# A change to a kernel

A Trainium2 kernel in raw Bass. Each change is traced through the code before it is run; then its result is given, and at the end why.

## The inputs

The reference program's inputs, by name, type and shape:

~~~text
L0_attn_hidden_states: float32 [4, 256, 256]
L0_attn_W_qkvz: float32 [256, 8192]
L0_attn_W_ba: float32 [256, 32]
L0_attn_conv_weight: float32 [6144, 4]
L0_attn_dt_bias: float32 [16]
L0_attn_A_log: float32 [16]
L0_attn_norm_weight: float32 [128]
L0_attn_W_out: float32 [2048, 256]
L0_ffn_W_up: float32 [1024, 256]
L0_ffn_W_gate: float32 [1024, 256]
L0_ffn_W_down: float32 [256, 1024]
~~~

## The kernel

This version passes the check below. Parts that the changes do not touch are left out, as marked.

~~~python
from contextlib import ExitStack
import concourse.bass as bass
from concourse import mybir
F32 = mybir.dt.float32
ALU = mybir.AluOpType
ACT = mybir.ActivationFunctionType
AX = mybir.AxisListType
P = 128
T, D = 1024, 256
KT = D // P
NH, DH = 16, 128
NU = T // P
SEG = 256
NP = NH // 2
NB16 = P // 16
E = 1024
ET = E // P
LN_EPS, L2_EPS, RMS_EPS, Q_EPS = 1e-5, 1e-6, 1e-6, 1e-8
K_, Q_, V_ = 0, 1, 2
W_COL = {K_: DH, Q_: 0, V_: 2 * DH}
CONV_S = {K_: 1, Q_: 0, V_: 2}
PREP = {}
for g in range(4):
    PREP["kT", g] = 2 * g
    PREP["qT", g] = 2 * g + 1
# ... lines 26 to 44 stand in the diff
def turn_of(phase, key):
    return (PREP if phase == "prep" else SOLVE)[key]
def bank_of(phase, key):
    return turn_of(phase, key) % 4
def filled_at(phase, n, key):
    return n * N_TURNS + ((0 if phase == "prep" else N_PREP) + turn_of(phase, key) + 1)
# ... lines 51 to 59 left out
    return phase, n, next(k for k, v in table.items() if v == t)
def tap_at(n, turn, tap):
    return n * 36 + (6 * (turn // 2) + 2 * tap + turn % 2 + 1)
def wait(eng, sem, value):
    if isinstance(value, int) and value <= 0:
        return
    eng.wait_ge(sem, value)
def m_blocks(lv):
    s = 16 << lv
    return [(a, a + s, a + s, a + 2 * s) for a in range(0, P, 2 * s)]
def x_blocks(lv):
    s = 16 << lv
    if s == 16:
# ... lines 73 to 79 stand in the diff
    wq_d = W_qkvz.rearrange("(k p) (n h c) -> n p k h c", p=P, n=NP, h=2)
    wout_d = W_out.rearrange("(n h p) d -> n p h d", n=NP, h=2)
# ... lines 82 to 85 left out
    with ExitStack() as ctx:
        def sb(name, shape):
            return ctx.enter_context(nc.sbuf_tensor(name, shape, F32))
        def sem(name):
            return ctx.enter_context(nc.semaphore(name))
        x_sb = sb("x_sb", [P, NU, D])
        xnT = sb("xnT", [P, KT, T])
# ... lines 93 to 96 left out
        ones = sb("ones", [P, P])
        w_qkv = sb("w_qkv", [P, KT, 2, 3 * DH])
        w_z = sb("w_z", [P, KT, 2, DH])
        w_conv = sb("w_conv", [P, 3, 2, 4])
# ... lines 101 to 105 left out
        conv = sb("conv", [P, 4, 512])
        chan = sb("chan", [P, 2, 3, T])
        decays = sb("decays", [P, 3, 2 * T])
        gcb = decays[:, 0, :].rearrange("p (h t) -> p h t", h=2)
        Wd = decays[:, 1, :].rearrange("p (u t) -> p u t", t=P)
        Wi = decays[:, 2, :].rearrange("p (u t) -> p u t", t=P)
        cols_all = sb("cols_all", [P, NH, 3, NU])
        cols = sb("cols", [P, 2, 3, NU])
        eg = sb("eg", [P, 2, 4, P])
        sq = sb("sq", [P, 4, 512])
        ss = sb("ss", [P, 16])
        sst = sb("sst", [P, 16])
        rt = sb("rt", [P, 16])
        rs = sb("rs", [P, 16])
        negc = sb("negc", [P, 16])
        fk = sb("fk", [P, 16])
        ssq = sb("ssq", [P, 16])
        qe = sb("qe", [P, 16])
        zs = sb("zs", [P, 16, P])
        kd = sb("kd", [P, 2, 4, P])
        kp = sb("kp", [P, 2, 4, P])
        qp = sb("qp", [P, 2, 4, P])
        vt = sb("vt", [P, 16, P])
        Lneg = sb("Lneg", [P, 16, P])
# ... lines 130 to 133 left out
        M = sb("M", [P, 16, P])
        X = sb("X", [P, 16, P])
        Y = sb("Y", [P, 16, P])
        ye = sb("ye", [P, 2, 4, P])
        yo = sb("yo", [P, 2, 4, P])
        S = sb("S", [P, 2, 4, P])
# ... lines 140 to 147 left out
        spare = sb("spare", [P, 1])
# ... lines 149 to 153 left out
        scale = sb("scale", [P, 3])
# ... lines 155 to 168 left out
        proj = [ctx.enter_context(nc.psum_tensor(f"proj{i}", [P, 512], F32)) for i in range(4)]
        work = [ctx.enter_context(nc.psum_tensor(f"work{i}", [P, 512], F32)) for i in range(4)]
        x_loaded, small_loaded, ffn_loaded = sem("x_loaded"), sem("small_loaded"), sem("ffn_loaded")
        wqkv_loaded, conv_loaded, wz_loaded, wo_loaded = (sem("wqkv_loaded"), sem("conv_loaded"),
                                                          sem("wz_loaded"), sem("wo_loaded"))
        gcb_loaded, cols_loaded = sem("gcb_loaded"), sem("cols_loaded")
        gc_stored, l_stored, l_loaded = sem("gc_stored"), sem("l_stored"), sem("l_loaded")
        x_stored, mx_loaded, out_stored = sem("x_stored"), sem("mx_loaded"), sem("out_stored")
        consts_step, consts_ready = sem("consts_step"), sem("consts_ready")
        ln_step, xn_ready, xnT_filled, xnT_ready = (sem("ln_step"), sem("xn_ready"), sem("xnT_filled"),
                                                    sem("xnT_ready"))
        ba_filled, rows_act, rows_dve, rows_ready = (sem("ba_filled"), sem("rows_act"), sem("rows_dve"),
                                                     sem("rows_ready"))
        colsT_filled, colsT_ready = sem("colsT_filled"), sem("colsT_ready")
        proj_filled, tap3_done, taps_done, silu_done = (sem("proj_filled"), sem("tap3_done"),
                                                        sem("taps_done"), sem("silu_done"))
# ... lines 185 to 192 stand in the diff
        ye_ready, s_ready, r_ready, yo_ready = sem("ye_ready"), sem("s_ready"), sem("r_ready"), sem("yo_ready")
# ... lines 194 to 200 stand in the diff
        asum_ready, total_filled, quant_step, digits_ready = (
            sem("asum_ready"), sem("total_filled"), sem("quant_step"), sem("digits_ready"))
        wT_filled, wT_ready = sem("wT_filled"), sem("wT_ready")
        x1_step, xn2_ready, xn2T_filled, xn2T_ready = (sem("x1_step"), sem("xn2_ready"),
# ... lines 205 to 208 left out
        def four(ap):
            return ap[:].rearrange("p (a b) -> p a b", a=4)
        def units(g):
            return slice(4 * g, 4 * g + 4)
# ... lines 213 to 216 left out
        def _(sp):
# ... lines 218 to 230 left out
            def load_qkv(n):
                constant_wait()
                wait(sp, proj_filled, n * 12)
                for k in range(KT):
                    sp.dma_start(w_qkv[:, k], pick(wq_d[:, :, k, :, 0:3 * DH], n)).then_inc(wqkv_loaded, 16)
                constant_wait()
# ... lines 237 to 249 stand in the diff
                    pair = cols_all[:, 2 * n:2 * n + 2]
                else:
                    rows = gc_d[bass.ds(n * 2, 2), :]
                    pair = cols_all[:, bass.ds(n * 2, 2)]
                sp.dma_start(gcb, rows.partition_broadcast(P)).then_inc(gcb_loaded, 16)
# ... lines 255 to 267 stand in the diff
                sp.wait_ge(mx_zeroed, n * 2)
                for i, t in enumerate((X, M)):
                    for b in range(NB16):
                        sp.dma_start(t[16 * b:16 * b + 16, :, 16 * b:16 * b + 16],
                                     blk_in_d[:, b, i].rearrange("u r c -> r u c")).then_inc(mx_loaded, 16)
            def load_wo(m, n):
                constant_wait()
                wait(sp, acc_done, m * 4)
                sp.dma_start(w_o[:], pick(wout_d, m)).then_inc(wo_loaded, 16)
            load_qkv(0)
            sp.wait_ge(rows_dve, 12)
# ... lines 279 to 297 stand in the diff
                sp.dma_start(raw[:, i].rearrange("p (t d) -> p t d", d=D),
# ... lines 299 to 306 left out
        def _(pool):
# ... lines 308 to 318 left out
            pool.memset(attn_out[:], 0.0).then_inc(consts_ready, 1)
            pool.wait_ge(consts_step, 7)
            select(ident, ident[:], 0, [[-1, P]], 1, ALU.not_equal, 1.0)
            select(strict, strict[:], 0, [[-1, P]], 1, ALU.is_gt, 0.0)
# ... lines 323 to 369 stand in the diff
                    read_by["gram", g, t] = [(l_ready, 8, 2 * g + t + 1)]
                for lv in range(3):
# ... lines 372 to 383 left out
            def bank(phase, n, key):
                earlier = before(phase, n, key)
                if earlier is not None:
# ... lines 387 to 408 stand in the diff
                    ps = bank("prep", n, (name, g))
                    for j in range(4):
                        u = 4 * (g % 2) + j
                        ins = pe.transpose(ps[:, j * P:(j + 1) * P], chan[:, g // 2, s, u * P:(u + 1) * P],
                                           ident[:])
                    ins.then_inc(work_filled, 1)
                for g in range(4):
                    turned("kT", K_, g)
                    turned("qT", Q_, g)
                for g in range(4):
                    for t in range(2):
                        ps = bank("prep", n, ("gram", g, t))
                        for j in range(2):
                            u = 4 * (g % 2) + 2 * t + j
                            ins = pe.matmul(ps[:, j * 2 * P:(j + 1) * 2 * P],
                                            chan[:, g // 2, K_, u * P:(u + 1) * P],
                                            chan[:, g // 2, K_:V_, u * P:(u + 1) * P], start=True, stop=True)
# ... lines 426 to 440 stand in the diff
                    ts = terms(j)
# ... lines 442 to 461 stand in the diff
                for h in range(2):
# ... lines 463 to 468 stand in the diff
                    product(m, ("o_even", h), lambda j: [(attnT[:, 8 * h + 2 * j, :], ye[:, h, j, :])])
# ... lines 470 to 504 left out
            for i in range(2):
                for t in range(2):
                    for k in range(KT):
# ... lines 508 to 514 stand in the diff
                for u in range(NU):
                    at = (i * NU + u) * NH
                    ins = pe.transpose(work[0][:, at:at + NH], rows[:, u * P:(u + 1) * P], ident[0:NH, 0:NH])
            ins.then_inc(colsT_filled, 1)
# ... lines 519 to 527 stand in the diff
            pe.matmul(proj[0][:, 0:3], ones[:], asum[:], start=True, stop=True).then_inc(total_filled, 1)
            pe.wait_ge(digits_ready, 3)
            for i in range(3):
                for q in range(4):
                    turn = 4 * i + q
# ... lines 533 to 575 left out
        def _(act):
# ... lines 577 to 647 stand in the diff
                    evict(("state", h), S[:, h], s_ready)
                def square(par, h):
                    name = ("o_even", "o_odd")[par]
                    x = 2 * par + h
                    ps = filled("solve", m, (name, h))
# ... lines 653 to 672 left out
                for par, name in enumerate(("oT_even", "oT_odd")):
                    for h in range(2):
                        x = 2 * par + h
                        ps = filled("solve", m, (name, h))
                        ins = act.activation(oT[x].rearrange("p (a b) -> p a b", a=4), ps, ACT.Copy,
                                             scale=nw[:, 0:1])
                        ins.then_inc(oT_ready, 1)
            def inverse_root(u0, u1, norm):
                act.wait_ge(var_ready, norm)
# ... lines 682 to 687 stand in the diff
                act.activation(xnT[:, i // 2, 512 * (i % 2):512 * (i % 2) + 512], proj[i][:],
                               ACT.Copy).then_inc(xnT_ready, 1)
# ... lines 690 to 692 left out
                               ACT.Sigmoid).then_inc(rows_act, 1)
# ... lines 694 to 699 stand in the diff
            act.wait_ge(rows_act, 6)
# ... lines 701 to 713 stand in the diff
            for i in range(3):
# ... lines 715 to 728 left out
            for i in range(2 * ET):
                act.wait_ge(up_filled, i + 1)
                if i >= 2:
# ... lines 732 to 737 stand in the diff
        def _(dve):
# ... lines 739 to 745 stand in the diff
                        turn = 2 * pair + i
                        d = tap + 1
                        if tap == 0:
                            dve.wait_ge(tap3_done, n * 12 + (turn + 1))
                        else:
                            dve.wait_ge(taps_done, tap_at(n, turn, tap - 1))
                        acc = conv[:, turn % 4, :].rearrange("p (b t) -> p b t", t=SEG)[:, :, d:]
                        src = proj[turn % 4][:].rearrange("p (b t) -> p b t", t=SEG)[:, :, 0:SEG - d]
# ... lines 754 to 807 stand in the diff
                        dve.tensor_tensor(Lneg[:, us, :], ps[:, :, 0:P], Wd[:, us, :], ALU.mult)
                        ins = dve.tensor_tensor(attnT[:, us, :], ps[:, :, P:2 * P], Wi[:, us, :], ALU.mult)
                        ins.then_inc(l_ready, 1)
# ... lines 811 to 829 left out
            def gated(m, par, h):
                x = 2 * par + h
                ps = four(filled("solve", m, (("o_even", "o_odd")[par], h)))
                dve.wait_ge(fac_ready, m * 2 + (par + 1))
                for j in range(4):
                    ins = dve.scalar_tensor_tensor(out=og[:, x, j, :], in0=ps[:, j, :],
                                                   scalar=fac[:, x, j:j + 1],
# ... lines 837 to 849 stand in the diff
                        u = 8 * h + 2 * j + 1
                        ins = dve.scalar_tensor_tensor(out=vt[:, u, :], in0=ps[:, j, :],
                                                       scalar=negc[:, u:u + 1], in1=vt[:, u, :],
# ... lines 853 to 859 stand in the diff
                            for h in range(2):
                                mean_square(m, p, h)
                            for h in range(2):
                                gated(m, p, h)
                    for t in range(2):
                        ps = filled("solve", m, (name, t))[:].rearrange("p (a b) -> p a b", a=2)
                        acc = attn_out[:, 4 * t + par:4 * t + 4:2, :]
                        wait(dve, acc_done, m * 4)
                        ins = dve.tensor_tensor(acc, ps, acc, ALU.add)
                        ins.then_inc(acc_done, 1)
# ... lines 870 to 904 left out
            dve.tensor_tensor(dif_r.rearrange("p (u t) -> p u t", t=P),
# ... lines 906 to 913 stand in the diff
                            ).then_inc(colsT_ready, 1)
# ... lines 915 to 928 stand in the diff
                              ALU.add).then_inc(quant_step, 1)
            dve.wait_ge(quant_step, 1)
            dve.tensor_scalar(half[:], scale[:], 0.5, None, ALU.mult).then_inc(quant_step, 1)
# ... lines 932 to 1008 left out
~~~

## The check

Each version is built for the chip and then run in the instruction-level simulator with its race detector on. The run must end, and the outputs must be finite and agree with the reference within bounds. A version can fail by a data race, a semaphore race, a deadlock, NaN or inf, wrong values, a read of memory that it has not written, or a refusal by the build. The simulator fills memory that was never written with NaN and refuses most reads of bytes that still belong to an earlier tile.

## Change 1, to the kernel above

~~~diff
--- before.py
+++ after.py
@@ -26,19 +26,28 @@
     PREP["gram", g, 0] = 8 + 2 * g
     PREP["gram", g, 1] = 9 + 2 * g
     PREP["vT", g] = 16 + g
-    PREP["z", g] = 20 + g
 SOLVE = {}
 for g in range(4):
+    SOLVE["z", g] = g
     for lv in range(2):
-        SOLVE["LM", lv, g] = 12 * lv + g
-        SOLVE["MY", lv, g] = 12 * lv + 4 + 2 * g
-        SOLVE["YX", lv, g] = 12 * lv + 5 + 2 * g
-    SOLVE["LM", 2, g] = 24 + g
-    SOLVE["MY", 2, g] = 28 + g
+        SOLVE["LM", lv, g] = 4 + 12 * lv + g
+        SOLVE["MY", lv, g] = 8 + 12 * lv + 2 * g
+        SOLVE["YX", lv, g] = 9 + 12 * lv + 2 * g
+    SOLVE["LM", 2, g] = 28 + g
+    SOLVE["MY", 2, g] = 32 + g
 for h in range(2):
-    for at, name in ((32, "y_even"), (34, "state"), (36, "kS"), (38, "o_even"), (40, "y_odd"),
-                     (42, "o_odd"), (44, "oT_even"), (46, "out_even"), (48, "oT_odd"), (50, "out_odd")):
+    for at, name in ((36, "y_even"), (38, "state"), (40, "kS"), (42, "o_even"), (44, "y_odd"),
+                     (46, "o_odd"), (48, "oT_even"), (50, "out_even"), (52, "oT_odd"), (54, "out_odd")):
         SOLVE[name, h] = at + h
+MIXED = [("proj", 0), ("z", 0), ("proj", 1), ("z", 1), ("silu", 0), ("proj", 2), ("z", 2), ("silu", 1), ("z", 3)]
+for lv in range(3):
+    MIXED += [("LM", lv, g) for g in range(4)]
+    MIXED += [("silu", lv + 2), ("proj", lv + 3)]
+    for g in range(4):
+        MIXED += [("MY", lv, g)] + ([("YX", lv, g)] if lv < 2 else [])
+        if lv < 2 and g % 2:
+            MIXED += [("abs", 2 * lv + g // 2)]
+MIXED += [("silu", 5), ("decay",)]
 N_PREP, N_SOLVE = len(PREP), len(SOLVE)
 N_TURNS = N_PREP + N_SOLVE
 assert N_PREP % 4 == 0 and N_SOLVE % 4 == 0
@@ -73,7 +82,7 @@
         return [(a, a + 32, a, a + 16) for a in range(0, P, 32)]
     return [(a + s, a + 2 * s, a, a + s) for a in range(0, P, 2 * s)]
 N_INV = 31
-N_PREP_STEP = 4 * 2
+N_PREP_STEP = 2 * 2
 def sandwich(nc, x, W_qkvz, W_ba, conv_w, dt_bias, A_log, norm_w, W_out, W_up, W_gate, W_down, out):
     x_t = x.rearrange("b s d -> (b s) d").rearrange("(u p) d -> p u d", p=P)
     out_t = out.rearrange("b s d -> (b s) d").rearrange("(u p) d -> p u d", p=P)
@@ -185,8 +194,8 @@
         work_filled = sem("work_filled")
         z_ready, eg_ready, abs_done, w_ready, sq_ready, sq_read = (
             sem("z_ready"), sem("eg_ready"), sem("abs_done"), sem("w_ready"), sem("sq_ready"), sem("sq_read"))
-        prep_step, negc_ready, kd_ready, masked, kq_ready, mx_zeroed = (
-            sem("prep_step"), sem("negc_ready"), sem("kd_ready"), sem("masked"), sem("kq_ready"),
+        prep_step, negc_ready, kd_ready, masked, scaled, kq_ready, mx_zeroed = (
+            sem("prep_step"), sem("negc_ready"), sem("kd_ready"), sem("masked"), sem("scaled"), sem("kq_ready"),
             sem("mx_zeroed"))
         l_ready, vt_ready, inv_step = sem("l_ready"), sem("vt_ready"), sem("inv_step")
         y_ready, m_ready, xj_ready = sem("y_ready"), sem("m_ready"), sem("xj_ready")
@@ -194,7 +203,7 @@
         sqo_ready, sqo_read, rms_ready, og_ready, oT_ready, acc_done = (
             sem("sqo_ready"), sem("sqo_read"), sem("rms_ready"), sem("og_ready"), sem("oT_ready"),
             sem("acc_done"))
-        fk_ready, spared = sem("fk_ready"), sem("spared")
+        fk_ready, qe_ready, spared = sem("fk_ready"), sem("qe_ready"), sem("spared")
         lnk_done, rs_ready, lno_done, fac_ready = (sem("lnk_done"), sem("rs_ready"), sem("lno_done"),
                                                    sem("fac_ready"))
         var_ready, lnv_done, rstd_ready = sem("var_ready"), sem("lnv_done"), sem("rstd_ready")
@@ -237,13 +246,13 @@
                 wait(sp, taps_done, n * 36)
                 for s in range(3):
                     sp.dma_start(w_conv[:, s], pick(conv_d[:, :, s], n)).then_inc(conv_loaded, 16)
-            def load_prep(n):
+            def load_z(n):
                 constant_wait()
                 wait(sp, z_ready, n * 4)
                 for k in range(KT):
                     sp.dma_start(w_z[:, k], pick(wq_d[:, :, k, :, 3 * DH:4 * DH], n)).then_inc(wz_loaded, 16)
+            def load_gates(n):
                 constant_wait()
-                wait(sp, w_ready, n * 4)
                 wait(sp, eg_ready, n * 2)
                 if isinstance(n, int):
                     rows = gc_d[2 * n:2 * n + 2, :]
@@ -255,13 +264,14 @@
                 constant_wait()
                 wait(sp, vt_ready, n * 4)
                 sp.dma_start(cols[:], pair).then_inc(cols_loaded, 16)
-            def blocks(m, n):
+            def blocks_out(m, n):
                 sp.wait_ge(l_ready, n * 8)
                 for b in range(NB16):
                     sp.dma_start(blk_out_d[:, b].rearrange("u r c -> r u c"),
                                  Lneg[16 * b:16 * b + 16, :, 16 * b:16 * b + 16]).then_inc(l_stored, 16)
                 sp.wait_ge(l_stored, n * (16 * NB16))
                 sp.dma_start(lb[:], blk_out_d.rearrange("u b r c -> (u b) r c")).then_inc(l_loaded, 16)
+            def blocks_in(m, n):
                 sp.wait_ge(inv_step, n * N_INV)
                 sp.dma_start(blk_in_d.rearrange("u b x r c -> (u b) x r c"), xm[:]).then_inc(x_stored, 16)
                 sp.wait_ge(x_stored, n * 16)
@@ -279,19 +289,23 @@
             sp.dma_start(gc_d, gc_r).then_inc(gc_stored, 16)
             sp.wait_ge(gc_stored, 16)
             sp.wait_ge(colsT_ready, 1)
-            load_prep(0)
+            load_gates(0)
+            load_z(0)
             load_qkv(1)
             def body(n, more):
-                load_prep(n)
+                blocks_out(n - 1, n)
+                load_gates(n)
+                blocks_in(n - 1, n)
                 load_wo(n - 1, n)
-                blocks(n - 1, n)
+                load_z(n)
                 if more:
                     load_qkv(n + 1)
             with sp.Fori(1, NP - 1) as n:
                 body(n, True)
             body(NP - 1, False)
+            blocks_out(NP - 1, NP)
+            blocks_in(NP - 1, NP)
             load_wo(NP - 1, NP)
-            blocks(NP - 1, NP)
             sp.wait_ge(l_ready, 8 * NP)
             sp.wait_ge(w_ready, 4 * NP)
             for i, w in enumerate((W_up, W_gate)):
@@ -323,47 +337,47 @@
             select(upper, upper[:], 0, [[1, P]], -1, ALU.is_ge, 0.0)
             select(Y, Y[:], 0, [[0, 16], [-1, P]], 1, ALU.not_equal, 1.0)
             select(xm, xm[:], 0, [[0, 2], [-1, 16], [1, 16]], 0, ALU.not_equal, 1.0)
-            def prepare(n, first):
-                if first:
-                    pool.wait_ge(consts_ready, 7)
-                    pool.memset(M[:], 0.0).then_inc(mx_zeroed, 1)
-                    pool.memset(X[:], 0.0).then_inc(mx_zeroed, 1)
-                else:
-                    pool.wait_ge(work_filled, filled_at("solve", n - 1, ("o_odd", 1)))
-                    pool.wait_ge(spared, n - 1)
-                    pool.tensor_tensor(spare[:], ones[:, 0:1], ones[:, 0:1], ALU.mult).then_inc(spared, 1)
-                    pool.memset(M[:], 0.0).then_inc(mx_zeroed, 1)
-                    pool.memset(X[:], 0.0).then_inc(mx_zeroed, 1)
+            def masks(n):
+                wait(pool, l_ready, n * 8)
                 for g in range(4):
-                    h = g // 2
                     pool.wait_ge(w_ready, n * 4 + (g + 1))
-                    wait(pool, l_ready, n * 8)
                     w4 = Wd[:, units(g), :]
                     pool.tensor_tensor(Wi[:, units(g), :], w4, upper[:].unsqueeze(1).broadcast_to([P, 4, P]),
                                        ALU.mult).then_inc(masked, 1)
-                    pool.wait_ge(masked, n * 12 + (3 * g + 1))
+                    pool.wait_ge(masked, n * 8 + (2 * g + 1))
                     pool.tensor_tensor(w4, w4, strict[:].unsqueeze(1).broadcast_to([P, 4, P]),
                                        ALU.mult).then_inc(masked, 1)
-                    pool.wait_ge(negc_ready, n * 4 + (g + 1))
-                    pool.wait_ge(masked, n * 12 + (3 * g + 2))
+            def prepare(n):
+                for g in range(4):
+                    w4 = Wd[:, units(g), :]
+                    pool.wait_ge(negc_ready, n * 2 + (g // 2 + 1))
+                    pool.wait_ge(masked, n * 8 + (2 * g + 2))
                     pool.tensor_tensor(w4, w4, negc[:, units(g)].unsqueeze(2).broadcast_to([P, 4, P]),
-                                       ALU.mult).then_inc(masked, 1)
-                    if g % 2 == 0:
-                        pool.wait_ge(eg_ready, n * 2 + (h + 1))
-                        pool.wait_ge(silu_done, n * 12 + 12)
-                        for s, t in ((K_, kp), (Q_, qp)):
-                            src = chan[:, h, s, :].rearrange("p (u t) -> p u t", t=P)[:, 1::2, :]
-                            ins = pool.tensor_tensor(t[:, h], src, eg[:, h], ALU.mult)
-                        ins.then_inc(kq_ready, 1)
-            prepare(0, True)
+                                       ALU.mult).then_inc(scaled, 1)
+                wait(pool, work_filled, filled_at("solve", n - 1, ("o_odd", 1)))
+                wait(pool, spared, n)
+                pool.tensor_tensor(spare[:], ones[:, 0:1], ones[:, 0:1], ALU.mult).then_inc(spared, 1)
+                pool.memset(M[:], 0.0).then_inc(mx_zeroed, 1)
+                pool.memset(X[:], 0.0).then_inc(mx_zeroed, 1)
+                for h in range(2):
+                    pool.wait_ge(eg_ready, n * 2 + (h + 1))
+                    pool.wait_ge(silu_done, n * 12 + 12)
+                    for s, t in ((K_, kp), (Q_, qp)):
+                        src = chan[:, h, s, :].rearrange("p (u t) -> p u t", t=P)[:, 1::2, :]
+                        ins = pool.tensor_tensor(t[:, h], src, eg[:, h], ALU.mult)
+                    ins.then_inc(kq_ready, 1)
+            pool.wait_ge(consts_ready, 7)
+            masks(0)
+            prepare(0)
             with pool.Fori(1, NP) as n:
-                prepare(n, False)
+                masks(n)
+                prepare(n)
         @block.tensor
         def _(pe):
             read_by = {}
             for g in range(4):
                 read_by["z", g] = [(z_ready, 4, g + 1)]
-                read_by["kT", g] = [(sq_ready, 8, 2 * g + 1), (kd_ready, 5, g + 1)]
+                read_by["kT", g] = [(kd_ready, 4, g + 1)]
                 read_by["qT", g] = [(sq_ready, 8, 2 * g + 2)]
                 read_by["vT", g] = [(vt_ready, 4, g + 1)]
                 for t in range(2):
@@ -387,22 +401,32 @@
                     for done, per, count in read_by[earlier[2]]:
                         pe.wait_ge(done, earlier[1] * per + count)
                 return work[bank_of(phase, key)]
-            def project(n):
-                pe.wait_ge(wqkv_loaded, n * (16 * KT) + 16 * KT)
-                for h in range(2):
-                    for s in range(3):
-                        for t in range(2):
-                            turn = 6 * h + 2 * s + t
-                            if turn >= 4:
-                                pe.wait_ge(taps_done, tap_at(n, turn - 4, 2))
-                            elif not (isinstance(n, int) and n == 0):
-                                pe.wait_ge(taps_done, tap_at(n, turn + 8, 2) - 36)
-                            c = W_COL[s]
-                            for k in range(KT):
-                                ins = pe.matmul(proj[turn % 4][:], w_qkv[:, k, h, c:c + DH],
-                                                xnT[:, k, 512 * t:512 * t + 512],
-                                                start=(k == 0), stop=(k == KT - 1))
-                            ins.then_inc(proj_filled, 1)
+            def project(n, p):
+                if p == 0:
+                    pe.wait_ge(wqkv_loaded, n * (16 * KT) + 16 * KT)
+                h, s = p // 3, p % 3
+                for t in range(2):
+                    turn = 2 * p + t
+                    if turn >= 4:
+                        pe.wait_ge(taps_done, tap_at(n, turn - 4, 2))
+                    elif not (isinstance(n, int) and n == 0):
+                        pe.wait_ge(taps_done, tap_at(n, turn + 8, 2) - 36)
+                    c = W_COL[s]
+                    for k in range(KT):
+                        ins = pe.matmul(proj[turn % 4][:], w_qkv[:, k, h, c:c + DH],
+                                        xnT[:, k, 512 * t:512 * t + 512],
+                                        start=(k == 0), stop=(k == KT - 1))
+                    ins.then_inc(proj_filled, 1)
+            def z_product(m, g):
+                if g == 0:
+                    pe.wait_ge(wz_loaded, m * (16 * KT) + 16 * KT)
+                ps = bank("solve", m, ("z", g))
+                for j in range(4):
+                    u = 4 * (g % 2) + j
+                    for k in range(KT):
+                        ins = pe.matmul(ps[:, j * P:(j + 1) * P], xnT[:, k, u * P:(u + 1) * P],
+                                        w_z[:, k, g // 2, :], start=(k == 0), stop=(k == KT - 1))
+                ins.then_inc(work_filled, 1)
             def prepare(n):
                 pe.wait_ge(silu_done, n * 12 + 12)
                 def turned(name, s, g):
@@ -426,15 +450,6 @@
                         ins.then_inc(work_filled, 1)
                 for g in range(4):
                     turned("vT", V_, g)
-                pe.wait_ge(wz_loaded, n * (16 * KT) + 16 * KT)
-                for g in range(4):
-                    ps = bank("prep", n, ("z", g))
-                    for j in range(4):
-                        u = 4 * (g % 2) + j
-                        for k in range(KT):
-                            ins = pe.matmul(ps[:, j * P:(j + 1) * P], xnT[:, k, u * P:(u + 1) * P],
-                                            w_z[:, k, g // 2, :], start=(k == 0), stop=(k == KT - 1))
-                    ins.then_inc(work_filled, 1)
             def product(n, key, terms):
                 ps = bank("solve", n, key)
                 for j in range(4):
@@ -442,20 +457,33 @@
                     for i, (a, b) in enumerate(ts):
                         ins = pe.matmul(ps[:, j * P:(j + 1) * P], a, b, start=(i == 0), stop=(i == len(ts) - 1))
                 ins.then_inc(work_filled, 1)
+            def join(m, key):
+                name, lv, g = key
+                if key == ("LM", 0, 0):
+                    pe.wait_ge(mx_loaded, m * (32 * NB16) + 32 * NB16)
+                if name == "LM":
+                    if lv:
+                        pe.wait_ge(m_ready, m * 12 + (4 * (lv - 1) + g + 1))
+                    product(m, key, lambda j: [(Lneg[:, 4 * g + j, :], M[:, 4 * g + j, :])])
+                elif name == "MY":
+                    pe.wait_ge(y_ready, m * 12 + (4 * lv + g + 1))
+                    if lv:
+                        pe.wait_ge(xj_ready, m * 8 + (4 * (lv - 1) + g + 1))
+                    product(m, key, lambda j: [(X[:, 4 * g + j, :], Y[:, 4 * g + j, :])])
+                else:
+                    product(m, key, lambda j: [(Y[:, 4 * g + j, :], X[:, 4 * g + j, :])])
+            def mixed(n, m):
+                for step in MIXED:
+                    if step[0] == "proj":
+                        if n is not None:
+                            project(n, step[1])
+                    elif step[0] in ("silu", "abs", "decay") or m is None:
+                        pass
+                    elif step[0] == "z":
+                        z_product(m, step[1])
+                    else:
+                        join(m, step)
             def solve(m):
-                pe.wait_ge(mx_loaded, m * (32 * NB16) + 32 * NB16)
-                for lv in range(3):
-                    for g in range(4):
-                        if lv:
-                            pe.wait_ge(m_ready, m * 12 + (4 * (lv - 1) + g + 1))
-                        product(m, ("LM", lv, g), lambda j: [(Lneg[:, 4 * g + j, :], M[:, 4 * g + j, :])])
-                    for g in range(4):
-                        pe.wait_ge(y_ready, m * 12 + (4 * lv + g + 1))
-                        if lv:
-                            pe.wait_ge(xj_ready, m * 8 + (4 * (lv - 1) + g + 1))
-                        product(m, ("MY", lv, g), lambda j: [(X[:, 4 * g + j, :], Y[:, 4 * g + j, :])])
-                        if lv < 2:
-                            product(m, ("YX", lv, g), lambda j: [(Y[:, 4 * g + j, :], X[:, 4 * g + j, :])])
                 pe.wait_ge(m_ready, m * 12 + 12)
                 for h in range(2):
                     product(m, ("y_even", h), lambda j: [(M[:, 8 * h + 2 * j, :], vt[:, 8 * h + 2 * j, :])])
@@ -463,6 +491,7 @@
                     pe.wait_ge(ye_ready, m * 2 + (h + 1))
                     product(m, ("state", h), lambda j: [(kd[:, h, j, :], ye[:, h, j, :])])
                 for h in range(2):
+                    pe.wait_ge(kq_ready, m * 2 + (h + 1))
                     pe.wait_ge(s_ready, m * 2 + (h + 1))
                     product(m, ("kS", h), lambda j: [(kp[:, h, j, :], S[:, h, j, :])])
                 for h in range(2):
@@ -508,7 +537,7 @@
                         ins = pe.matmul(work[2 * i + t][0:NH, :], wba[:, k, i::2],
                                         xnT[:, k, 512 * t:512 * t + 512], start=(k == 0), stop=(k == KT - 1))
                     ins.then_inc(ba_filled, 1)
-            project(0)
+            mixed(0, None)
             pe.wait_ge(rows_dve, 14)
             pe.wait_ge(rows_ready, 1)
             for i, rows in enumerate((ngc_r, beta_r, egl_r)):
@@ -519,9 +548,10 @@
             pe.wait_ge(colsT_ready, 1)
             prepare(0)
             with pe.Fori(1, NP) as n:
-                project(n)
+                mixed(n, n - 1)
                 solve(n - 1)
                 prepare(n)
+            mixed(None, NP - 1)
             solve(NP - 1)
             pe.wait_ge(asum_ready, 3)
             pe.wait_ge(taps_done, 36 * NP)
@@ -577,71 +607,99 @@
             def filled(phase, n, key):
                 act.wait_ge(work_filled, filled_at(phase, n, key))
                 return four(work[bank_of(phase, key)])
-            def project(n):
-                act.wait_ge(conv_loaded, n * 48 + 48)
-                for p in range(8):
-                    if p < 6:
-                        for i in range(2):
-                            turn = 2 * p + i
-                            h, s = turn // 6, (turn // 2) % 3
-                            act.wait_ge(proj_filled, n * 12 + (turn + 1))
-                            wait(act, silu_done, n * 12 + (turn - 3))
-                            act.activation(conv[:, turn % 4, :], proj[turn % 4][:], ACT.Copy,
-                                           scale=w_conv[:, CONV_S[s], h, 3:4]).then_inc(tap3_done, 1)
-                    if p >= 1 and p < 7:
-                        for i in range(2):
-                            turn = 2 * (p - 1) + i
-                            h, s = turn // 6, (turn // 2) % 3
-                            act.wait_ge(taps_done, tap_at(n, turn, 2))
-                            act.activation(chan[:, h, s, 512 * i:512 * i + 512], conv[:, turn % 4, :],
-                                           ACT.Silu).then_inc(silu_done, 1)
-            def prepare(n):
-                act.wait_ge(gcb_loaded, n * 16 + 16)
-                act.wait_ge(cols_loaded, n * 16 + 16)
+            def project(n, p):
+                if p == 0:
+                    act.wait_ge(conv_loaded, n * 48 + 48)
+                for turn in (2 * p, 2 * p + 1):
+                    act.wait_ge(proj_filled, n * 12 + (turn + 1))
+                    wait(act, silu_done, n * 12 + (turn - 3))
+                    act.activation(conv[:, turn % 4, :], proj[turn % 4][:], ACT.Copy,
+                                   scale=w_conv[:, CONV_S[p % 3], p // 3, 3:4]).then_inc(tap3_done, 1)
+            def silu(n, p):
+                if p == 0:
+                    wait(act, kq_ready, n * 2)
+                for i in range(2):
+                    turn = 2 * p + i
+                    act.wait_ge(taps_done, tap_at(n, turn, 2))
+                    act.activation(chan[:, p // 3, p % 3, 512 * i:512 * i + 512], conv[:, turn % 4, :],
+                                   ACT.Silu).then_inc(silu_done, 1)
+            def z_silu(m, g):
+                wait(act, og_ready, m * 4)
+                ps = filled("solve", m, ("z", g))
+                act.activation(zs[:, units(g), :], ps, ACT.Silu).then_inc(z_ready, 1)
+            def distance(n, g):
+                if g == 0:
+                    act.wait_ge(gcb_loaded, n * 16 + 16)
+                    act.wait_ge(cols_loaded, n * 16 + 16)
+                    wait(act, l_ready, n * 8)
+                for j in range(4):
+                    u = 4 * (g % 2) + j
+                    ins = act.activation(Wd[:, 4 * g + j, :], gcb[:, g // 2, u * P:(u + 1) * P], ACT.Abs,
+                                         bias=cols[:, g // 2, 0, u:u + 1])
+                ins.then_inc(abs_done, 1)
+            def decay(n):
                 wait(act, kq_ready, n * 2)
-                wait(act, l_ready, n * 8)
                 for g in range(4):
-                    h = g // 2
-                    if g % 2 == 0:
-                        src = gcb[:, h, :].rearrange("p (u t) -> p u t", t=P)[:, 1::2, :]
-                        act.activation(eg[:, h], src, ACT.Exp).then_inc(eg_ready, 1)
-                    for j in range(4):
-                        u = 4 * (g % 2) + j
-                        ins = act.activation(Wd[:, 4 * g + j, :], gcb[:, h, u * P:(u + 1) * P], ACT.Abs,
-                                             bias=cols[:, h, 0, u:u + 1])
-                    ins.then_inc(abs_done, 1)
                     act.wait_ge(abs_done, n * 4 + (g + 1))
                     act.activation(Wd[:, units(g), :], Wd[:, units(g), :], ACT.Exp,
                                    scale=-1.0).then_inc(w_ready, 1)
+                for h in range(2):
+                    src = gcb[:, h, :].rearrange("p (u t) -> p u t", t=P)[:, 1::2, :]
+                    act.activation(eg[:, h], src, ACT.Exp).then_inc(eg_ready, 1)
+            def prepare(n):
+                for g in range(4):
                     for i, name in enumerate(("kT", "qT")):
                         ps = filled("prep", n, (name, g))
                         turn = 2 * g + i
                         if turn >= 4:
                             act.wait_ge(sq_read, n * 8 + (turn - 3))
-                        ins = act.activation(sq[:, turn % 4, :].rearrange("p (a b) -> p a b", a=4), ps,
-                                             ACT.Square)
-                        ins.then_inc(sq_ready, 1)
+                        act.activation(sq[:, turn % 4, :].rearrange("p (a b) -> p a b", a=4), ps,
+                                       ACT.Square).then_inc(sq_ready, 1)
+                        if name == "kT":
+                            for j in (0, 2):
+                                u = 4 * (g % 2) + j
+                                ins = act.activation(kd[:, g // 2, u // 2, :], ps[:, j, :], ACT.Copy,
+                                                     scale=cols[:, g // 2, 2, u:u + 1])
+                            ins.then_inc(kd_ready, 1)
                 act.wait_ge(prep_step, n * N_PREP_STEP + N_PREP_STEP)
                 act.activation(lnk[:], sst[:], ACT.Ln).then_inc(lnk_done, 1)
                 act.wait_ge(lnk_done, n + 1)
                 act.activation(rs[:], lnk[:], ACT.Exp, scale=-0.5).then_inc(rs_ready, 1)
-                wait(act, og_ready, n * 4)
-                for g in range(4):
-                    ps = filled("prep", n, ("z", g))
-                    ins = act.activation(zs[:, units(g), :], ps, ACT.Silu)
-                    ins.then_inc(z_ready, 1)
+            def join(m, key):
+                name, lv, g = key
+                if name == "YX":
+                    return
+                dst, done = (Y, y_ready) if name == "LM" else (M, m_ready)
+                ps = filled("solve", m, key)
+                for p0, p1, c0, c1 in m_blocks(lv):
+                    ins = act.activation(dst[p0:p1, units(g), c0:c1], ps[p0:p1, :, c0:c1], ACT.Copy)
+                ins.then_inc(done, 1)
+            def mixed(n, m):
+                for step in MIXED:
+                    if step[0] in ("proj", "silu", "abs", "decay"):
+                        if n is None:
+                            continue
+                        if step[0] == "proj":
+                            project(n, step[1])
+                        elif step[0] == "silu":
+                            silu(n, step[1])
+                        elif step[0] == "abs":
+                            if m is not None:
+                                distance(n, step[1])
+                        elif m is not None:
+                            act.preload_act_table_set("natural_log_exp_and_others")
+                            decay(n)
+                    elif m is None:
+                        continue
+                    elif step[0] == "z":
+                        z_silu(m, step[1])
+                    else:
+                        join(m, step)
             def solve(m):
                 def evict(key, dst, done):
                     ps = filled("solve", m, key)
                     ins = act.activation(dst, ps, ACT.Copy)
                     ins.then_inc(done, 1)
-                for lv in range(3):
-                    for name, dst, done in (("LM", Y, y_ready), ("MY", M, m_ready)):
-                        for g in range(4):
-                            ps = filled("solve", m, (name, lv, g))
-                            for p0, p1, c0, c1 in m_blocks(lv):
-                                ins = act.activation(dst[p0:p1, units(g), c0:c1], ps[p0:p1, :, c0:c1], ACT.Copy)
-                            ins.then_inc(done, 1)
                 for h in range(2):
                     evict(("y_even", h), ye[:, h], ye_ready)
                 for h in range(2):
@@ -682,6 +740,7 @@
                 act.activation(lnv[:, u0:u1], rstd[:, u0:u1], ACT.Ln).then_inc(lnv_done, 1)
                 act.wait_ge(lnv_done, norm)
                 act.activation(rstd[:, u0:u1], lnv[:, u0:u1], ACT.Exp, scale=-0.5).then_inc(rstd_ready, 1)
+            act.preload_act_table_set("natural_log_exp_and_others")
             inverse_root(0, NU, 1)
             for i in range(4):
                 act.wait_ge(xnT_filled, i + 1)
@@ -694,6 +753,7 @@
             for t in range(2):
                 act.activation(t1_r[:, 512 * t:512 * t + 512], work[2 + t][0:NH, :], ACT.Abs,
                                bias=dtb[:, 0:1]).then_inc(rows_act, 1)
+            act.preload_act_table_set("natural_log_exp_and_others")
             act.activation(expA[:], alog[:], ACT.Exp).then_inc(rows_act, 1)
             act.wait_ge(rows_act, 4)
             act.activation(t1_r, t1_r, ACT.Exp, scale=-1.0).then_inc(rows_act, 1)
@@ -701,13 +761,19 @@
             act.activation(t1_r, t1_r, ACT.Ln, bias=1.0).then_inc(rows_act, 1)
             act.wait_ge(rows_dve, 13)
             act.activation(egl_r, dif_r, ACT.Exp).then_inc(rows_ready, 1)
-            project(0)
+            mixed(0, None)
             act.wait_ge(colsT_ready, 1)
+            for g in range(4):
+                distance(0, g)
+            act.preload_act_table_set("natural_log_exp_and_others")
+            decay(0)
             prepare(0)
             with act.Fori(1, NP) as n:
-                project(n)
+                mixed(n, n - 1)
                 solve(n - 1)
                 prepare(n)
+            mixed(None, NP - 1)
+            act.preload_act_table_set("natural_log_exp_and_others")
             solve(NP - 1)
             act.wait_ge(ffn_loaded, 48)
             act.wait_ge(silu_done, 12 * NP)
@@ -732,6 +798,7 @@
                     act.wait_ge(hid_ready, i - 1)
                 act.activation(conv[:, i % 2, :], proj[2 * (i % 2)][:], ACT.Silu,
                                scale=scale[:, 0:1]).then_inc(silu_up, 1)
+            act.preload_act_table_set("natural_log_exp_and_others")
             inverse_root(0, 4, 4)
             inverse_root(4, 8, 5)
         @block.vector
@@ -739,7 +806,7 @@
             def filled(phase, n, key):
                 dve.wait_ge(work_filled, filled_at(phase, n, key))
                 return work[bank_of(phase, key)]
-            def taps(n, pair):
+            def taps(n, pair, between=iter(())):
                 h, s = pair // 3, pair % 3
                 for tap in range(3):
                     for i in range(2):
@@ -754,54 +821,49 @@
                         dve.scalar_tensor_tensor(out=acc, in0=src,
                                                  scalar=w_conv[:, CONV_S[s], h, 2 - tap:3 - tap],
                                                  in1=acc, op0=ALU.mult, op1=ALU.add).then_inc(taps_done, 1)
+                        for _ in range(6):
+                            next(between, None)
             def substitute(m):
-                dve.wait_ge(l_loaded, m * 16 + 16)
-                wait(dve, x_stored, m * 16)
-                k = 0
                 for i in range(1, 16):
                     pv = prod[:, 0:i * i].rearrange("p (c j) -> p c j", j=i)
-                    if k:
-                        dve.wait_ge(inv_step, m * N_INV + k)
+                    if i == 1:
+                        dve.wait_ge(l_loaded, m * 16 + 16)
+                        wait(dve, x_stored, m * 16)
+                    else:
+                        dve.wait_ge(inv_step, m * N_INV + (2 * i - 2))
                     dve.tensor_tensor(pv, lb[:, i, 0:i].unsqueeze(1).broadcast_to([P, i, i]),
                                       xm[:, 0, 0:i, 0:i].rearrange("p j c -> p c j"),
                                       ALU.mult).then_inc(inv_step, 1)
-                    k += 1
-                    dve.wait_ge(inv_step, m * N_INV + k)
+                    yield
+                    dve.wait_ge(inv_step, m * N_INV + (2 * i - 1))
                     dve.tensor_reduce(xm[:, 0, i, 0:i], pv, AX.X, ALU.add).then_inc(inv_step, 1)
-                    k += 1
-                dve.wait_ge(inv_step, m * N_INV + k)
+                    yield
+                dve.wait_ge(inv_step, m * N_INV + (N_INV - 1))
                 dve.tensor_copy(xm[:, 1], xm[:, 0].rearrange("p r c -> p c r")).then_inc(inv_step, 1)
-                assert k + 1 == N_INV
+                yield
             def prepare(n):
                 dve.wait_ge(cols_loaded, n * 16 + 16)
                 for g in range(4):
-                    h, c0 = g // 2, 4 * (g % 2)
-                    us = units(g)
-                    beta = cols[:, h, 1, c0:c0 + 4]
-                    b0 = n * N_PREP_STEP + 2 * g
-                    dve.wait_ge(sq_ready, n * 8 + (2 * g + 1))
-                    ins = dve.tensor_reduce(ss[:, us], sq[:, (2 * g) % 4, :].rearrange("p (a b) -> p a b", a=4),
-                                            AX.X, ALU.add)
-                    ins.then_inc(sq_read, 1)
-                    dve.wait_ge(sq_read, n * 8 + (2 * g + 1))
-                    dve.tensor_scalar(sst[:, us], ss[:, us], L2_EPS, None, ALU.add).then_inc(prep_step, 1)
-                    dve.wait_ge(prep_step, b0 + 1)
-                    dve.reciprocal(rt[:, us], sst[:, us]).then_inc(prep_step, 1)
-                    dve.wait_ge(prep_step, b0 + 2)
-                    dve.scalar_tensor_tensor(out=negc[:, us], in0=rt[:, us], scalar=-1.0, in1=beta,
-                                             op0=ALU.mult, op1=ALU.mult).then_inc(negc_ready, 1)
-                    ps = four(filled("prep", n, ("kT", g)))
-                    ins = dve.tensor_tensor(kd[:, h, c0 // 2:c0 // 2 + 2, :], ps[:, 0::2, :],
-                                            cols[:, h, 2, c0:c0 + 4:2].unsqueeze(2).broadcast_to([P, 2, P]),
-                                            ALU.mult)
-                    ins.then_inc(kd_ready, 1)
-                    dve.wait_ge(sq_ready, n * 8 + (2 * g + 2))
-                    dve.tensor_reduce(ssq[:, us], sq[:, (2 * g + 1) % 4, :].rearrange("p (a b) -> p a b", a=4),
-                                      AX.X, ALU.add).then_inc(sq_read, 1)
+                    for i, t in enumerate((ss, ssq)):
+                        turn = 2 * g + i
+                        dve.wait_ge(sq_ready, n * 8 + (turn + 1))
+                        dve.tensor_reduce(t[:, units(g)], sq[:, turn % 4, :].rearrange("p (a b) -> p a b", a=4),
+                                          AX.X, ALU.add).then_inc(sq_read, 1)
+                    if g % 2:
+                        h = g // 2
+                        us = slice(8 * h, 8 * h + 8)
+                        dve.wait_ge(sq_read, n * 8 + (2 * g + 1))
+                        dve.tensor_scalar(sst[:, us], ss[:, us], L2_EPS, None, ALU.add).then_inc(prep_step, 1)
+                        dve.wait_ge(prep_step, n * N_PREP_STEP + (2 * h + 1))
+                        dve.reciprocal(rt[:, us], sst[:, us]).then_inc(prep_step, 1)
+                        dve.wait_ge(prep_step, n * N_PREP_STEP + (2 * h + 2))
+                        dve.scalar_tensor_tensor(out=negc[:, us], in0=rt[:, us], scalar=-1.0,
+                                                 in1=cols[:, h, 1, :],
+                                                 op0=ALU.mult, op1=ALU.mult).then_inc(negc_ready, 1)
                 dve.wait_ge(sq_read, n * 8 + 8)
-                dve.tensor_scalar(qe[:], ssq[:], L2_EPS, DH * RMS_EPS, ALU.add, ALU.mult).then_inc(kd_ready, 1)
+                dve.tensor_scalar(qe[:], ssq[:], L2_EPS, DH * RMS_EPS, ALU.add, ALU.mult).then_inc(qe_ready, 1)
                 for g in range(4):
-                    dve.wait_ge(masked, n * 12 + (3 * g + 3))
+                    dve.wait_ge(scaled, n * 4 + (g + 1))
                     for t in range(2):
                         ps = filled("prep", n, ("gram", g, t))[:].rearrange("p (a b) -> p a b", a=2)
                         us = slice(4 * g + 2 * t, 4 * g + 2 * t + 2)
@@ -837,13 +899,22 @@
                                                    in1=zs[:, 8 * h + 2 * j + par, :],
                                                    op0=ALU.mult, op1=ALU.mult)
                 ins.then_inc(og_ready, 1)
-            def solve(m):
-                for lv in range(2):
-                    for g in range(4):
-                        ps = four(filled("solve", m, ("YX", lv, g)))
+            def mixed(n, m):
+                between = iter(()) if m is None else substitute(m)
+                for step in MIXED:
+                    if step[0] == "proj":
+                        if n is not None:
+                            taps(n, step[1], iter(()) if step[1] < 1 else between)
+                    elif step == ("LM", 0, 0) and m is not None:
+                        for _ in between:
+                            pass
+                    elif step[0] == "YX" and m is not None:
+                        lv, g = step[1:]
+                        ps = four(filled("solve", m, step))
                         for p0, p1, c0, c1 in x_blocks(lv):
                             ins = dve.tensor_copy(X[p0:p1, units(g), c0:c1], ps[p0:p1, :, c0:c1])
                         ins.then_inc(xj_ready, 1)
+            def solve(m):
                 for h in range(2):
                     ps = four(filled("solve", m, ("kS", h)))
                     for j in range(4):
@@ -853,7 +924,7 @@
                                                        op0=ALU.mult, op1=ALU.add)
                     ins.then_inc(r_ready, 1)
                 dve.wait_ge(z_ready, m * 4 + 4)
-                dve.wait_ge(kd_ready, m * 5 + 5)
+                dve.wait_ge(qe_ready, m + 1)
                 for par, name in enumerate(("out_even", "out_odd")):
                     if par == 0:
                         for p in range(2):
@@ -906,8 +977,7 @@
                               gc3[:, :, P - 1:P].broadcast_to([NH, NU, P]), gc3,
                               ALU.subtract).then_inc(rows_dve, 1)
             dve.tensor_scalar(ngc_r, gc_r, -1.0, None, ALU.mult).then_inc(rows_dve, 1)
-            for p in range(6):
-                taps(0, p)
+            mixed(0, None)
             dve.wait_ge(colsT_filled, 1)
             dve.tensor_copy(cols_all[:].rearrange("p h q u -> p q u h"),
                             work[0][:, 0:3 * NU * NH].rearrange("p (q u h) -> p q u h", q=3, u=NU)
@@ -915,14 +985,10 @@
             dve.wait_ge(gc_stored, 16)
             prepare(0)
             with dve.Fori(1, NP) as n:
-                taps(n, 0)
-                taps(n, 1)
-                substitute(n - 1)
-                for p in range(2, 6):
-                    taps(n, p)
+                mixed(n, n - 1)
                 solve(n - 1)
                 prepare(n)
-            substitute(NP - 1)
+            mixed(None, NP - 1)
             solve(NP - 1)
             dve.wait_ge(total_filled, 1)
             dve.tensor_scalar(scale[:], proj[0][:, 0:3], 1.0 / (D * E), Q_EPS, ALU.mult,
~~~

### Trace

1. The hunks, in order.
- Tables: z moves from `PREP` to `SOLVE` turns 0..3, later solve turns shift by 4, and `MIXED` is new.
- `N_PREP_STEP` goes from 8 to 4. New semaphores are `scaled` and `qe_ready`.
- SP: `load_prep` splits into `load_z` and `load_gates`, `blocks` into `blocks_out` and `blocks_in`, and the body is reordered.
- Pool: split into `masks` (2 `masked` per group) and `prepare` (`scaled`, zeroing, `kq_ready`).
- PE: `project(n, p)`, `z_product`, `join`, `mixed`, and a `kq_ready` wait before kS.
- ACT: `silu`, `z_silu`, `distance`, `decay`, kd made on ACT, and `preload_act_table_set`.
- DVE: `substitute` becomes a generator inside `taps`, negc is made per head, and qe gets its own semaphore.

2. Turn numbering. `PREP` has 8+8+4 = 20 entries. `SOLVE` has z 0..3, lv0 4..15, lv1 16..27, LM2 28..31, MY2 32..35, then ten pairs at 36..55, so 56. Both divide by 4, and `N_TURNS` stays 76. The PE issue order in `MIXED` is z0..z3, LM0..3, MY0, YX0, MY1, YX1 and so on. That gives turns 8,9,10,11 for lv0, as the table has it. Order and banks agree.

3. Does moving z break bank reuse? z g lands in bank g, whose previous turn is vT g (16+g), so PE takes `vt_ready`. LM(0,g) then reuses the bank after `z_ready`. `z_product(m)` needs `wz_loaded`; `load_z(n)` waits `z_ready, n * 4`, so w_z(n-1) is consumed first. zs is rewritten only after `wait(act, og_ready, m * 4)`. These close.

4. Deadlock on a middle trip, n=3, m=2. SP has issued `load_qkv(3)` in body(2) after `proj_filled` 36, which mixed(2,1) supplies. body(3): `blocks_out(2,3)` needs l_ready 24 from prepare(2); `load_gates(3)` needs eg_ready 6 and vt_ready 12, both from prepare-side work of 2. `blocks_in(2,3)` needs inv_step 93 and mx_zeroed 6.
- ACT order: proj0, z0, proj1, z1, silu0, proj2. Turns 4,5 need silu_done 36+1 and 36+2, from silu0. silu0 needs taps of turns 0,1, which DVE does in pair 0 before any substitution.
- DVE pair 1 interleaves `substitute`: six taps × six `next` gives 36 ≥ 31 yields, so inv_step is finished there. It waits on l_loaded, which SP sends without needing DVE.
- PE proj2 needs taps of turns 0,1; proj3 (turns 6,7) needs turns 2,3, DVE pair 1. LM(0,0) then needs mx_loaded, which follows inv_step.
- lv0: ACT silu2 needs pair 2 taps, which DVE traces before its LM entry. proj3 needs silu_done +3,+4, from silu1. lv2 ends with proj5 (silu_done +7,+8, from silu3), then silu5. No cycle.

5. First and last trips. mixed(0, None) does projections, taps and silu only; distance(0) follows `colsT_ready`, which DVE raises after its taps, and SP then loads gates. mixed(None, 7) has no taps, so `for _ in between` at LM(0,0) runs the whole substitution. SP's final `blocks_out(7,8)` and `blocks_in(7,8)` precede `load_wo`, which asks acc_done 28, from solve(6). Both ends run.

6. `substitute` counts: i=1 gives 1 then waits 1, gives 2; i=2 waits 2. The last reduce gives 30; the copy waits `N_INV - 1` = 30 and gives 31. prod and xm reuse is ordered; xm also by x_stored m*16, lb by SP having waited inv_step in the earlier `blocks_in`.

7. Is chan overwritten early? silu(n,0) waits `kq_ready, n * 2` for Pool's reads. PE's gram and vT reads of n-1 are not covered by that. However, z_silu(m,0) precedes silu0 on ACT and waits for z0, which PE issues after prepare(n-1); matmuls complete in program order. Closed by `ps = filled("solve", m, ("z", g))`.

8. Pool. `masks(n)` waits l_ready n*8, so Wi and Wd of n-1 are free; `masked` runs n*8+1..8, and `prepare` waits n*8+2g+2. `negc_ready` is two per pair, waited n*2+g//2+1. `scaled` is four, read by DVE at n*4+g+1. M and X are zeroed only after o_odd of n-1 is filled; for n=0 that value is 20+47+1-76 < 0 and skipped. spared is waited at n and rises by one per call. kp and qp follow the same o_odd wait, so kS and o_odd of n-1 have read them. The new `pe.wait_ge(kq_ready, m * 2 + (h + 1))` orders the later kS and o_odd.

9. Could zeroing now wait on something that needs it? Pool prepare(n) needs o_odd of n-1; `blocks_in(n-1, n)` needs mx_zeroed 2n, that is Pool prepare(n-1), which needs o_odd of n-2. It is behind, so it is satisfiable. decay(n) needs kq of n-1, likewise behind.

10. Wd, gcb and cols. `distance(n, 0)` waits gcb, cols and l_ready n*8; `decay` waits abs_done before the in-place Exp. eg is written after the distances, so eg_ready n*2 covers every gcb read. Gram(1,0) at turn 10 replaces kT 3 (turn 6) and waits kd_ready n*4+4. vT follows on PE, then DVE's vt. Ordered.

11. kd on ACT. For g=1, j=0,2 give u=4,6, slots 2,3, with scale `cols[:, 0, 2, u:u + 1]`, a [P,1] fp32 operand: the Trainium skill's ScalarE page allows a per-partition scale and a PSUM source. The previous state product has been evicted in ACT's solve(n-1), so kd may be overwritten. State(n) waits ye_ready, raised by ACT later in its FIFO. kT's `read_by` now names only kd_ready; Square is earlier on the same in-order engine. One engine now reads that bank instead of two.

12. DVE prepare. At odd g, sq_read n*8+2g+1 covers ss for both groups of the head. prep_step waits n*4+2h+1 and +2; ACT waits n*4+4. negc takes 8 columns with `cols[:, h, 1, :]`, which is NU = 8. qe_ready is one per pair, waited m+1. Counts agree.

13. End loads into raw: whether raw shares decays is in left-out lines. If it does, gcb's last readers are now the eg Exps, after w_ready. `l_ready, 8 * NP` still covers them: it follows sq_ready of prepare(7), and ACT issues those Squares after decay(7) in a strict FIFO. Closed on the printed lines.

14. `preload_act_table_set` is a builder call not seen elsewhere in print; the Trainium skill does say the named set holds both exp and ln and that a back-end pass loads the set an activation needs. No wrong table follows from the lines.

15. Weighing: no certain fault was met. The riskiest new access is silu(n,0) into chan while PE may still read it, closed by z_silu's wait for z0. The remaining doubt is the preload call and left-out lines. The forecast is a pass.

Verdict before the run: it passes the check (chance of passing: 85 in 100).

### Result

The version passed the check.

## Why change 1 passed

A near version failed with a data race:

~~~text
RaceCondition: Single-core race (core 0)
READ(kp) without proper synchronization with prior op WRITE(kp) which is Pool instruction #168, but this READ is only synchronized with Pool instructions through #167.
Prior Instruction I-454 :  PL TensorTensor wait:S[silu_done]>=R[Pool_tmp_451] out=[dt.float32@kp_set:[[1024, 128], [1, 512]]] in=[dt.float32@chan_set+128:[[6144, 128], [256, 4], [1, 128]], dt.float32@eg_set:[[1024, 128], [1, 512]]] op=AluOpType.mult 
[cut]
~~~

From that version to this one:

~~~diff
--- before.py
+++ after.py
@@ -492,4 +492,5 @@
                     product(m, ("state", h), lambda j: [(kd[:, h, j, :], ye[:, h, j, :])])
                 for h in range(2):
+                    pe.wait_ge(kq_ready, m * 2 + (h + 1))
                     pe.wait_ge(s_ready, m * 2 + (h + 1))
                     product(m, ("kS", h), lambda j: [(kp[:, h, j, :], S[:, h, j, :])])
~~~

The easiest place to break is PE's ("kS", h) product, `product(m, ("kS", h), lambda j: [(kp[:, h, j, :], S[:, h, j, :])])`. It reads `kp`, which Pool writes.

In the earlier kernel Pool wrote `kp` and `qp` at g = 0 and g = 2, before the masking of g = 3. DVE's last l_ready waited for `masked` at n*12+12, and mx_loaded reached PE through that chain. PE was therefore ordered after both writes without naming them.

Pool's `prepare` now writes them last, after the `scaled` multiplies and after the memsets of M and X. l_ready needs only `scaled`, and `sp.wait_ge(mx_zeroed, n * 2)` reaches only as far as the memset of X. `s_ready` comes from ACT. In `mixed(n, n - 1)` ACT's `silu(n, 0)` has waited `kq_ready, n * 2`, so there `s_ready` carries Pool's writes for m = n - 1 to PE. `mixed(None, NP - 1)` runs no silu and no decay, so before the last `solve(NP - 1)` nothing carries them.

`pe.wait_ge(kq_ready, m * 2 + (h + 1))` restores the order. The increment sits on the `qp` multiply, which follows the `kp` multiply for the same h.

The near version lacks only that line. Its message names WRITE(kp), Pool #168, the multiply that waits on silu_done, and says the READ is ordered only through #167. #167 is likely the memset of X, and the reader likely kS with h = 0 in the last `solve(NP - 1)`; the register in the printed wait places the write inside Pool's loop.

The deciding rule is in the code and the message: PE must wait, directly or through another engine and on every trip, on something that Pool raises at or after that write.

On a chip. No chip run of this version is shown, and a pass in the simulator leaves that open.

The trace in hindsight. The forecast was right. Step 8 decided it: "The new `pe.wait_ge(kq_ready, m * 2 + (h + 1))` orders the later kS and o_odd." It did not see that the old order had come through `masked` and l_ready, and step 15 ranked `chan` as riskiest instead of `kp`.

Step 4 is false twice. "l_loaded, which SP sends without needing DVE": SP first waits l_ready 24, which DVE's prepare(0) to prepare(2) raise. "lv2 ends with proj5": four MY steps follow proj5.

Step 13 rested on left-out lines and step 14 on a guess about the preload call. The pass settles both doubts for the simulator only.

To carry over. When a producer's writes move behind the increment that a consumer used to be ordered by, find the last instruction of that engine which the consumer's remaining waits cover, and check that the moved write is not after it.
